# A change to a kernel

A Trainium2 kernel in raw Bass. Each change is traced through the code before it is run; then its result is given, and at the end why.

## The inputs

From the reference program:

~~~python
kernel_name = 'mk_metaformer_d2_conv_nhwc128_r4_13f1d5'
~~~

The reference program's inputs, by name, type and shape:

~~~text
x: float32 [1, 128, 128, 32]
L0_conv_mask: float32 [1, 128, 128]
L0_conv_ln1_w: float32 [32]
L0_conv_ln1_b: float32 [32]
L0_conv_pi_w: float32 [32, 32]
L0_conv_pi_b: float32 [32]
L0_conv_gi_w: float32 [32, 32]
L0_conv_gi_b: float32 [32]
L0_conv_ln2_w: float32 [16]
L0_conv_ln2_b: float32 [16]
L0_conv_po_w: float32 [16, 32]
L0_conv_po_b: float32 [32]
L0_conv_go_w: float32 [16, 32]
L0_conv_go_b: float32 [32]
L0_ffn_W: float32 [32, 32]
L0_ffn_V: float32 [32, 32]
L0_ffn_gamma: float32 [32]
L0_ffn_beta: float32 [32]
L1_conv_mask: float32 [1, 128, 128]
L1_conv_ln_in_w: float32 [32]
L1_conv_ln_in_b: float32 [32]
L1_conv_w_ap: float32 [32, 32]
L1_conv_b_ap: float32 [32]
L1_conv_w_ag: float32 [32, 32]
L1_conv_b_ag: float32 [32]
L1_conv_w_bp: float32 [32, 32]
L1_conv_b_bp: float32 [32]
L1_conv_w_bg: float32 [32, 32]
L1_conv_b_bg: float32 [32]
L1_conv_ln_out_w: float32 [32]
L1_conv_ln_out_b: float32 [32]
L1_conv_w_z: float32 [32, 32]
L1_conv_b_z: float32 [32]
L1_conv_w_g: float32 [32, 32]
L1_conv_b_g: float32 [32]
L1_ffn_router_w: float32 [32, 8]
L1_ffn_router_b: float32 [8]
L1_ffn_expert_w: float32 [8, 32, 32]
L1_ffn_expert_b: float32 [8, 32]
~~~

## The kernel

This version passes the check below. Parts that the changes do not touch are left out, as marked.

~~~python
from contextlib import ExitStack
import concourse.bass as bass
from concourse import mybir
ALU = mybir.AluOpType
ACT = mybir.ActivationFunctionType
AX = mybir.AxisListType
F32 = mybir.dt.float32
BF16 = mybir.dt.bfloat16
I32 = mybir.dt.int32
P = 128
C = 32
D2 = C // 2
S = P // C
TILES = P // S
HALF = P // 2
GROUP = 4
GROUPS = TILES // GROUP
BANK = 512
EXPERTS = 8
CHUNK = 16
NCHUNKS = P * P // CHUNK
FIRST = 4
SWEPT = CHUNK - FIRST
EPS_LN = 1e-5
EPS_C = 1e-6
STEPS = 16
POOL_SLOTS = 1
SAME = 2.0 ** -22
ROOT = float(0x5F3759DF)
CUBIC = 0.375
RAW = {"A": (0, 64), "C": (64, 192), "G": (192, 224), "Z": (224, 256), "R": (256, 264),
       "E": (264, 520), "W": (520, 552), "V": (552, 584), "gamma": (584, 585), "beta": (585, 586)}
NRAW = 586
RAW_O = (520, 584)
NROW = 584
LN_OF = {"A": 0, "C": 1, "G": 1, "Z": 2, "R": None, "E": None}
def build(nc, a, out):
    ctx = ExitStack()
    with ctx:
        def sb(name, shape, dt=F32):
            return ctx.enter_context(nc.sbuf_tensor(name, shape, dt))
        def sem(name):
            return ctx.enter_context(nc.semaphore(name))
# ... lines 44 to 49 left out
        xn = sb("xn", [P, 2, GROUP, P])
# ... lines 51 to 53 left out
        mask_c = sb("mask_c", [P, P])
        sums = sb("sums", [P, P])
        var = sb("var", [P, P])
        sd = sb("sd", [P, P])
        rstd = sb("rstd", [P, P])
# ... lines 59 to 118 left out
        ps = ctx.enter_context(nc.psum_tensor("ps", [P, 8 * BANK], F32))
        def bank(b, n=1):
            return ps[:, b * BANK:(b + n) * BANK]
# ... lines 122 to 154 left out
        f_prod = sem("f_prod")
        f_kept = sem("f_kept")
        s_step = [sem(f"s_step{st}") for st in range(2)]
        s_state = [sem(f"s_state{st}") for st in range(2)]
        r_step = [sem(f"r_step{st}") for st in range(2)]
        r_state = [sem(f"r_state{st}") for st in range(2)]
        ends_kept = sem("ends_kept")
        ends_again = sem("ends_again")
        flag_turned = sem("flag_turned")
        flag_set = sem("flag_set")
        y_turn = sem("y_turn")
        y_added = sem("y_added")
        d_logits = sem("d_logits")
        chosen = sem("chosen")
        d_exp = sem("d_exp")
        y_again = sem("y_again")
        halves = sem("halves")
        gate_ready = sem("gate_ready")
        gate_kept = sem("gate_kept")
        bn_act = sem("bn_act")
        bn_done = sem("bn_done")
        bn_var = sem("bn_var")
        block = ctx.enter_context(nc.Block())
        steps = [0]
        def chain(eng, ins):
            steps[0] += 1
            ins.then_inc(dve_step, 1)
            eng.wait_ge(dve_step, steps[0])
        class Norm:
            def __init__(self, name, chans, scale, eps):
                self.chans, self.scale, self.eps = chans, scale, eps
                self.squared = sem(name + "_squared")
                self.done = sem(name + "_done")
        QUARTERS = 4
        QT = P // QUARTERS
        def bcast(v, n):
            return v.unsqueeze(2).to_broadcast([P, v.shape[1], n])
        PIECES = ((0, 32), (32, 64), (64, 128))
        LAST = len(PIECES) - 1
        WHOLE = -1
        def piece(t, p):
            lo, hi = (0, P) if p == WHOLE else PIECES[p]
            return t[:, lo:hi]
        def quarter(t, q):
            return t[:, q * QT:(q + 1) * QT]
        def quarter_of(t, q, chans):
            return t[:, 0:P * chans].rearrange("p (j c) -> p j c", c=chans)[:, q * QT:(q + 1) * QT, :]
        def take_sum(dve, nm, src, q, ready):
            ready(q)
            dve.tensor_reduce(quarter(sums, q), quarter(src, q), AX.X, ALU.add)
        def take_square(act, nm, src, q, ready):
            ready(q)
            act.activation(quarter_of(squares, q, nm.chans), quarter(src, q), ACT.Square).then_inc(nm.squared, 1)
        def take_squares(dve, nm, q):
            dve.wait_ge(nm.squared, q + 1)
            return dve.tensor_reduce(quarter(var, q), quarter_of(squares, q, nm.chans), AX.X, ALU.add)
        def take_var(dve, nm, p):
            n = nm.chans
            chain(dve, dve.scalar_tensor_tensor(piece(newton, p), piece(sums, p), -nm.scale / (n * n), piece(sums, p),
                                                ALU.mult, ALU.mult))
            chain(dve, dve.scalar_tensor_tensor(piece(newton, p), piece(var, p), nm.scale / n, piece(newton, p),
                                                ALU.mult, ALU.add))
            chain(dve, dve.tensor_scalar(piece(sd, p), piece(newton, p), 0.0, nm.eps, ALU.max, ALU.add))
            take_rstd(dve, nm, p)
        def take_rstd(dve, nm, p):
            v, y, t = piece(sd, p), piece(rstd, p), piece(newton, p)
            chain(dve, dve.tensor_scalar(y.bitcast(I32), v.bitcast(I32), -0.5, ROOT, ALU.mult, ALU.add))
            chain(dve, dve.tensor_tensor(t, y, y, ALU.mult))
            chain(dve, dve.tensor_tensor(t, t, v, ALU.mult))
            chain(dve, dve.scalar_tensor_tensor(t, t, -10.0 / 3, t, ALU.add, ALU.mult))
            chain(dve, dve.scalar_tensor_tensor(y, t, 5.0, y, ALU.add, ALU.mult))
            chain(dve, dve.tensor_tensor(t, y, y, ALU.mult))
            chain(dve, dve.scalar_tensor_tensor(t, t, -0.5 * CUBIC ** 3, v, ALU.mult, ALU.mult))
            dve.scalar_tensor_tensor(y, t, 1.5 * CUBIC, y, ALU.add, ALU.mult).then_inc(nm.done, 1)
        def fused_dve(dve, nm, src, ready, scale, gate, meanwhile=None, late=None, after={}):
            def reduce(q):
                take_sum(dve, nm, src, q, ready)
                chain(dve, take_squares(dve, nm, q))
            reduce(0)
            if meanwhile:
                meanwhile()
            take_var(dve, nm, 0)
            dve.wait_ge(nm.done, 1)
            scale(0, 0, True)
            scale(1, 1, True)
            reduce(1)
            take_var(dve, nm, 1)
            dve.wait_ge(nm.done, 2)
            scale(2, 0, False)
            gate(0, 0, True)
            scale(3, 1, False)
            reduce(2)
            gate(1, 1, True)
            reduce(3)
            take_var(dve, nm, 2)
            dve.wait_ge(nm.done, 3)
            if after:
                for g in range(4, GROUPS + 2):
                    if g < GROUPS:
                        scale(g, g % 2, False)
                    gate(g - 2, g % 2, False)
                    if g - 2 in after:
                        after[g - 2]()
                return
            with dve.Fori(2, GROUPS // 2) as it:
                for b in range(2):
                    scale(2 * it + b, b, False)
                    gate(2 * it + b - 2, b, False)
            if late:
                late()
            gate(GROUPS - 2, 0, False)
            gate(GROUPS - 1, 1, False)
        def fused_pool(pool, nm, work):
            with pool.Fori(0, GROUPS // 2) as it:
                work(2 * it, 0, False)
                work(2 * it + 1, 1, False)
        def fused_act(act, nm, src, ready, copy, gate, after={}):
            take_square(act, nm, src, 0, ready)
            take_square(act, nm, src, 1, ready)
            copy(0, 0, True)
            take_square(act, nm, src, 2, ready)
            copy(1, 1, True)
            gate(0, 0, True)
            take_square(act, nm, src, 3, ready)
            copy(2, 0, False)
            gate(1, 1, True)
            copy(3, 1, False)
            gate(2, 0, False)
            for g in range(4, GROUPS):
                copy(g, g % 2, False)
                if g in after:
                    after[g]()
                gate(g - 1, (g - 1) % 2, False)
            gate(GROUPS - 1, 1, False)
        both = dict(scale=1.0 + EPS_LN, eps=EPS_LN * EPS_C)
# ... lines 290 to 292 left out
        n_c = Norm("nc", C, **both)
        n_z = Norm("nz", C, 1.0, EPS_LN)
        n_d = Norm("nd", C, 1.0, EPS_LN)
        def x_q(q):
            return x[:, q * QT:(q + 1) * QT, :]
        x_flat = x[:, :, :].rearrange("p j c -> p (j c)")
        prod_t = prod[:, :].rearrange("p (j c) -> p j c", c=C)
        pair_t = prod[:, 0:P * D2].rearrange("p (j c) -> p j c", c=D2)
        class Proj:
            def __init__(self, name):
                self.scaled = sem(name + "_scaled")
                self.turned = sem(name + "_turned")
                self.copied = sem(name + "_copied")
                self.projected = sem(name + "_projected")
                self.gates = sem(name + "_gates")
                self.masked = sem(name + "_masked")
                self.used = sem(name + "_used")
                self.added = sem(name + "_added")
        p_a, p_o, p_b, p_c, p_z, p_d = (Proj(n) for n in ("pa", "po", "pb", "pc", "pz", "pd"))
        def groups(eng, head, tail, last=True):
            head(0, 0, True)
            head(1, 1, True)
            tail(0, 0, True)
            with eng.Fori(1, GROUPS // 2) as it:
                head(2 * it, 0, False)
                tail(2 * it - 1, 1, False)
                head(2 * it + 1, 1, False)
                tail(2 * it, 0, False)
            tail(GROUPS - 1, 1, False)
        def groups_straight(eng, head, tail):
            for g in range(GROUPS):
                head(g, g % 2, g < 2)
                if g:
                    tail(g - 1, (g - 1) % 2, g - 1 < 2)
            tail(GROUPS - 1, 1, False)
        def groups_ahead(eng, head, tail):
            head(0, 0, True)
            head(1, 1, True)
# ... lines 331 to 340 left out
        def nothing(g, s, early):
            pass
        def scale_group(dve, pj, width, of):
            ntok = 16
            def f(g, s, early):
                if not early:
                    dve.wait_ge(pj.turned, g - 1)
                src = of[:, 0:P * width].rearrange("p (g t c) -> p g t c", t=ntok, c=width)
                r = rstd[:, :].rearrange("p (g t) -> p g t", t=ntok)
                dst = xn[:, s, :, :].rearrange("p a b -> p (a b)")[:, 0:ntok * width]
                rg = r[:, bass.ds(g, 1), :].rearrange("p a t -> p (a t)")
                dve.tensor_tensor(dst.rearrange("p (t c) -> p t c", c=width),
                                  src[:, bass.ds(g, 1), :, :].rearrange("p a t c -> p (a t) c"),
                                  bcast(rg, width), ALU.mult).then_inc(pj.scaled, 1)
            return f
        def turn_group(pe, pj, tiles=GROUP):
            def f(g, s, early):
                pe.wait_ge(pj.scaled, g + 1)
                if not early:
                    pe.wait_ge(pj.copied, g - 1)
                for t in range(tiles):
                    ins = pe.transpose(bank(s)[:, t * P:(t + 1) * P], xn[:, s, t, :], ident[:, :])
                ins.then_inc(pj.turned, 1)
            return f
        def copy_group(act, pj, tiles=GROUP):
            def f(g, s, early):
                act.wait_ge(pj.turned, g + 1)
                if not early:
                    act.wait_ge(pj.projected, g - 1)
                act.activation(xt[:, s, 0:tiles, :].rearrange("p a b -> p (a b)"),
                               bank(s)[:, 0:tiles * P], ACT.Copy).then_inc(pj.copied, 1)
            return f
        def row(v):
            return v.rearrange("(a n) -> a n", a=1)
        def col(v):
            return v.rearrange("(n a) -> n a", a=1)
        def weights_a():
            return [(lnv[:, 0:1], col(a["L0_conv_ln1_w"])),
                    (raw[0:C, 0:C], a["L0_conv_pi_w"]),
                    (raw[0:C, C:2 * C], a["L0_conv_gi_w"]),
                    (lnv[:, 1:2], col(a["L0_conv_ln1_b"])),
                    (raw[C:C + 1, 0:C], row(a["L0_conv_pi_b"])),
                    (raw[C:C + 1, C:2 * C], row(a["L0_conv_gi_b"]))]
# ... lines 384 to 407 left out
        def _(sp):
            def load_x(q):
                sp.dma_start(x_q(q), a["x"][0, :, q * QT:(q + 1) * QT, :]).then_inc(ld_x[q], 16)
            load_x(0)
            load_x(1)
            for dst, src in weights_a()[3:]:
                sp.dma_start(dst, src).then_inc(ld_a, 16)
            load_x(2)
            load_x(3)
            sp.dma_start(mask_a[:, :], a["L0_conv_mask"][0]).then_inc(ld_m, 16)
            for dst, src in weights():
                sp.dma_start(dst, src).then_inc(ld_w, 16)
            sp.dma_start(mask_c[:, :], a["L1_conv_mask"][0]).then_inc(ld_mc, 16)
            for g in range(GROUPS):
                sp.wait_ge(p_d.added, 4 * (g + 1))
                sp.dma_start(out[0, :, 16 * g:16 * g + 16, :], x[:, 16 * g:16 * g + 16, :]).then_inc(stored, 16)
            sp.wait_ge(stored, 16 * GROUPS)
        def split_rows(eng, chained, lo, hi):
            c = slice(lo, hi)
            chained(eng, eng.tensor_copy(b_hi[:, c], b_full[:, c]))
            chained(eng, eng.tensor_tensor(b_rest[:, c], b_full[:, c], b_hi[:, c], ALU.subtract))
            chained(eng, eng.tensor_copy(b_mid[:, c], b_rest[:, c]))
            chained(eng, eng.tensor_tensor(b_rest2[:, c], b_rest[:, c], b_mid[:, c], ALU.subtract))
            chained(eng, eng.tensor_scalar(rows[:, c], b_hi[:, c], third[:, 0:1], None, ALU.mult))
            chained(eng, eng.tensor_scalar(b_mid[:, c], b_mid[:, c], third[:, 1:2], None, ALU.mult))
            chained(eng, eng.tensor_scalar(b_rest2[:, c], b_rest2[:, c], third[:, 2:3], None, ALU.mult))
            chained(eng, eng.tensor_tensor(rows[:, c], rows[:, c], b_mid[:, c], ALU.add))
            chained(eng, eng.tensor_tensor(rows[:, c], rows[:, c], b_rest2[:, c], ALU.add))
        def block_diag(eng, dst, src, blk, nb, cols):
            return eng.tensor_tensor(dst, src.unsqueeze(1).to_broadcast([P, nb, cols]),
                                     blk[:, :].unsqueeze(2).to_broadcast([P, nb, cols]), ALU.mult)
        @block.gpsimd
        def _(pool):
            psteps = [0]
            def then(eng, ins):
                psteps[0] += 1
                ins.then_inc(pool_step, 1)
                eng.wait_ge(pool_step, psteps[0])
            def select(t, w, op, fill, base, mult, pattern):
                v = t[:, :].rearrange("p (a b) -> p a b", b=w) if w else t[:, :]
                return pool.affine_select(out=v, in_=v, compare_op=op, fill=fill, base=base,
                                          pattern=pattern, channel_multiplier=mult)
            pool.memset(blk4[:, :], 1.0)
            pool.memset(blk8[:, :], 1.0)
# ... lines 452 to 465 left out
            for e in range(EXPERTS):
                pool.memset(rank[:, e:e + 1], float(EXPERTS - e))
            def mask_gated(pj, msk, chans, per):
                def f(g, s, early):
                    n = 16 // per
                    if msk is mask_a:
                        pool.wait_ge(ld_m, 16)
                    for h in range(per):
                        pool.wait_ge(pj.used, per * g + h + 1)
                        m = msk[:, :].rearrange("p (g k) -> p g k", k=n)[:, bass.ds(per * g + h, 1), :]
                        v = gated[:, 0:chans, :].rearrange("p o (g k) -> p g o k", k=n)
                        v = v[:, bass.ds(per * g + h, 1), :, :].rearrange("p a o k -> p (a o) k")
                        pool.tensor_tensor(v, v, m.to_broadcast([P, chans, n]), ALU.mult).then_inc(pj.masked, 1)
                return f
# ... lines 480 to 487 left out
            def add_out(pj):
                def f(g, s, early):
                    pool.wait_ge(pj.used, g + 1)
                    v = x[:, :, :].rearrange("p (g t) c -> p g (t c)", t=16)[:, bass.ds(g, 1), :]
                    v = v.rearrange("p a n -> p (a n)")
                    pool.tensor_tensor(v, v, sg[:, s, :], ALU.add).then_inc(pj.added, 1)
                return f
            def mask_and_add(g, s, early):
                pool.wait_ge(p_o.used, g + 1)
                m = mask_a[:, :].rearrange("p (g t) -> p g t", t=16)[:, bass.ds(g, 1), :]
                v = sg[:, s, :].rearrange("p (t o) -> p t o", o=C)
                pool.tensor_tensor(v, v, bcast(m.rearrange("p a t -> p (a t)"), C),
                                   ALU.mult).then_inc(p_o.masked, 1)
                pool.wait_ge(p_o.masked, g + 1)
                add_out(p_o)(g, s, early)
            with pool.Fori(0, GROUPS // 2) as it:
                mask_and_add(2 * it, 0, False)
                mask_and_add(2 * it + 1, 1, False)
            pool.wait_ge(bn_dve, 4)
            split_rows(pool, then, 64, 520)
            for h in range(2):
                block_diag(pool, w_c[:, h, :, :], rep_w[:, 64 + 64 * h:128 + 64 * h], blk4, S, 2 * C)
            block_diag(pool, w_g[:, :, :], rep_w[:, 192:224], blk4, S, C)
            block_diag(pool, w_z[:, :, :], rep_w[:, 224:256], blk4, S, C)
            block_diag(pool, w_r[:, :, :], rep_w[:, 256:264], blk4, S, EXPERTS)
            then(pool, block_diag(pool, w_e[:, :, :], rep_w[:, 264:520], blk4, S, EXPERTS * C))
            pool.drain().then_inc(rest_built, 1)
            pool.wait_ge(ld_mc, 16)
            fused_pool(pool, n_c, mask_gated(p_c, mask_c, 2 * C, 2))
            fused_pool(pool, n_z, add_out(p_z))
            def scale_d(p):
                pool.wait_ge(n_d.done, p + 1)
                lo, hi = PIECES[p]
                for g in range(lo // 16, hi // 16):
                    scale_group(pool, p_d, C, x_flat)(g, g % 2, g < 2)
            for p in range(len(PIECES)):
                scale_d(p)
            def reduce_experts(u, s):
                m = mixed[:, s, :, :, :]
                n = EXPERTS // 2
                mine = m[:, S - POOL_SLOTS:S, :, :]
                pool.wait_ge(weighed, u + 1)
                pool.tensor_tensor(mine[:, :, 0:n, :], mine[:, :, 0:n, :], mine[:, :, n:2 * n, :],
                                   ALU.add).then_inc(halved, 1)
                pool.wait_ge(p_d.used, u + 1)
                for lvl in range(2):
                    pool.wait_ge(halved, 3 * u + lvl + 1)
                    n //= 2
                    pool.tensor_tensor(m[:, :, 0:n, :], m[:, :, 0:n, :], m[:, :, n:2 * n, :],
                                       ALU.add).then_inc(halved, 1)
                pool.wait_ge(halved, 3 * u + 3)
                v = x[:, :, :].rearrange("p (u t) c -> p u t c", t=S)[:, bass.ds(u, 1), :, :]
                v = v.rearrange("p a t c -> p (a t) c")
                pool.tensor_tensor(v, v, m[:, :, 0, :], ALU.add).then_inc(p_d.added, 1)
            with pool.Fori(0, TILES // 2) as it:
                reduce_experts(2 * it, 0)
                reduce_experts(2 * it + 1, 1)
        def flat(t, J):
            return t[:, bass.ds(J, 1), :].rearrange("p a i -> p (a i)") if not isinstance(J, int) else t[:, J, :]
        def sweep_pe(pe, stepped, state, base, first=False):
            def summed(st, k, b):
                return bank(2 + 2 * st + b)[:, 0:P]
            def step(k, b):
                for st in range(2):
                    pe.matmul(summed(st, k, b), w_bs[:, :], flat(x_cm, CHUNK * st + k), start=True,
                              stop=False, skip_group_check=True)
                for st in range(2):
                    pe.wait_ge(state[st], base + k)
                    pe.matmul(summed(st, k, b), v_t[:, :], flat(y_cm, CHUNK * st + k - 1), start=False,
                              stop=True, skip_group_check=True).then_inc(stepped[st], 1)
            if first:
                for st in range(2):
                    pe.matmul(summed(st, FIRST, FIRST % 2), w_bs[:, :], x_cm[:, CHUNK * st + FIRST, :],
                              start=True, stop=True, skip_group_check=True).then_inc(stepped[st], 1)
                begin = FIRST + 1
            else:
                pe.matmul(summed(0, 0, 0), w_bs[:, :], x_cm[:, 0, :], start=True, stop=False,
                          skip_group_check=True)
                pe.matmul(summed(0, 0, 0), v_next[:, :], ends[:, 1:P + 1], start=False, stop=False,
                          skip_group_check=True)
                pe.matmul(summed(0, 0, 0), v_wrap[:, :], ends[:, 0:P], start=False, stop=True,
                          skip_group_check=True).then_inc(stepped[0], 1)
                pe.matmul(summed(1, 0, 0), w_bs[:, :], x_cm[:, CHUNK, :], start=True, stop=False,
                          skip_group_check=True)
                pe.matmul(summed(1, 0, 0), v_t[:, :], ends[:, P + 1:2 * P + 1], start=False, stop=True,
                          skip_group_check=True).then_inc(stepped[1], 1)
                begin = 1
            for k in range(begin, begin + 3):
                step(k, k % 2)
            body = (CHUNK - begin - 3) // 2
            with pe.Fori(0, 2) as it:
                for k in range(body):
                    step(body * it + begin + 3 + k, (begin + 3 + k) % 2)
        def sweep_act(act, stepped, state, base, first=0):
            for k in range(first, CHUNK):
                for st in range(2):
                    act.wait_ge(stepped[st], base + k + 1)
                    act.activation(y_cm[:, CHUNK * st + k, :], bank(2 + 2 * st + k % 2)[:, 0:P],
                                   ACT.Sigmoid, bias=bn[:, 9:10]).then_inc(state[st], 1)
        def keep_ends(dve, signal):
            dve.tensor_copy(ends[:, 1:P + 1], y_cm[:, 2 * CHUNK - 1, :])
            dve.tensor_copy(ends[:, P + 1:2 * P + 1], y_cm[:, CHUNK - 1, :]).then_inc(signal, 1)
        def logits_at(q):
            return 0 if isinstance(q, int) and q == 0 else QUARTERS - q
        @block.tensor
        def _(pe):
            def repeat(dst, src, lhs, signal=None):
                ins = pe.matmul(dst, lhs, src, start=True, stop=True, skip_group_check=True)
                if signal:
                    ins.then_inc(signal, 1)
# ... lines 598 to 634 left out
                def f(g, s, early):
                    pe.wait_ge(pj.copied, g + 1)
                    if not early:
                        pe.wait_ge(pj.used, g - 1)
                    for h in range(2):
                        b = bank(2 + 2 * s + h)
                        bias_into(b, key)
                        for t in range(per):
                            n = BANK // per
                            ins = pe.matmul(b[:, t * n:(t + 1) * n], xt[:, s, per * h + t, :], mms,
                                            start=False, stop=(t == per - 1), skip_group_check=True)
                    ins.then_inc(pj.projected, 1)
# ... lines 647 to 703 left out
            def wx(g, s, early):
                pe.wait_ge(p_b.copied, g + 1)
                if not early:
                    pe.wait_ge(p_b.used, g - 1)
                v = x_cm.rearrange("p (g t) i -> p g (t i)", t=GROUP)[:, bass.ds(g, 1), :]
                pe.matmul(bank(2 + s), w_bt[:, :], v.rearrange("p a n -> p (a n)"), start=True,
                          stop=True).then_inc(p_b.projected, 1)
# ... lines 711 to 722 left out
            def turn_y(g):
                for t in range(GROUP):
                    ins = pe.transpose(bank(g)[:, t * P:(t + 1) * P], y_cm[:, GROUP * g + t, :], ident[:, :])
                return ins
            for st in range(2):
                pe.wait_ge(s_state[st], SWEPT + CHUNK)
            for g in (0, 1, 2):
                turn_y(g).then_inc(y_turn, 1)
            pe.wait_ge(ends_kept, 2)
            pe.transpose(bank(6)[0:1, 0:P], dmax[:, :], ident[:, :]).then_inc(flag_turned, 1)
            for g in (3, 4, 5, 7):
                turn_y(g).then_inc(y_turn, 1)
            pe.wait_ge(flag_set, 1)
            again = pe.value_load(flag_i[0:1, 0:1], min_val=0, max_val=1)
            with pe.If(again > 0):
# ... lines 738 to 742 left out
                for g in (0, 1, 2, 3, 4, 5, 7):
                    turn_y(g).then_inc(y_again, 1)
            turn_y(6).then_inc(y_turn, 1)
            pe.wait_ge(rest_built, 1)
            def project_c(g, s, early):
                pe.wait_ge(p_c.copied, g + 1)
                bias_into(bank(6 + s), "G")
                gv = bank(6 + s).rearrange("p (h r t n) -> p h t r n", h=2, r=2, t=2)
# ... lines 751 to 755 left out
                for h in range(2):
                    if not (early and s == 0):
                        pe.wait_ge(p_c.used, 2 * g + h - 1)
                    bias_halves((bank(2 + 2 * h), bank(3 + 2 * h)), "C")
                    for t in range(2):
                        for r in range(2):
                            rs = slice(HALF * r, HALF * r + HALF)
                            d = bank(2 + 2 * h + r).rearrange("p (h t n) -> p h t n", h=2, t=2)[:, :, t, :]
                            ins = pe.matmul(d, xt[rs, s, 2 * h + t, :],
                                            w_c[rs, :, 2 * r:2 * r + 2, :].rearrange("p h s c -> p h (s c)"),
                                            start=False, stop=(t == 1), skip_group_check=True)
                    ins.then_inc(halves, 1)
            groups(pe, turn_group(pe, p_c), project_c)
            pe.wait_ge(p_c.masked, 2 * GROUPS)
            def c_products(q):
                b = bank(4 + q % 2)
                pe.wait_ge(f_copy_a, q + 1)
                pe.wait_ge(f_copy_v, q + 1)
                if q >= 2:
                    pe.wait_ge(f_kept, q - 1)
                for t in range(4):
                    ins = pe.matmul(b[:, t * P:(t + 1) * P], gated_t[:, 4 * q + t, :],
                                    gated_t[:, C + 4 * q + t, :], start=True, stop=True, skip_group_check=True)
                ins.then_inc(f_prod, 1)
            for q in range(8):
# ... lines 781 to 792 left out
            def project_z(g, s, early):
                pe.wait_ge(p_z.copied, g + 1)
                if not early:
                    pe.wait_ge(p_z.used, g - 1)
                bias_into(bank(2 + s), "Z")
                for t in range(GROUP):
                    ins = pe.matmul(bank(2 + s)[:, t * P:(t + 1) * P], xt[:, s, t, :],
                                    w_z[:, :, :].rearrange("p s c -> p (s c)"), start=False,
                                    stop=(t == 3), skip_group_check=True)
                ins.then_inc(p_z.projected, 1)
# ... lines 803 to 820 left out
            def experts(u):
                s = u % 2
                if u >= 2:
                    pe.wait_ge(weighed, u - 1)
                bias_halves((bank(4 + 2 * s), bank(5 + 2 * s)), "E")
                for r in range(2):
                    rs = slice(HALF * r, HALF * r + HALF)
                    ins = pe.matmul(bank(4 + 2 * s + r), xd[rs, u, :],
                                    w_e[rs, 2 * r:2 * r + 2, :].rearrange("p s n -> p (s n)"),
                                    start=False, stop=True, skip_group_check=True)
                ins.then_inc(p_d.projected, 1)
# ... lines 832 to 842 left out
        def _(act):
            for dst, src in weights_a()[:3]:
                act.dma_start(dst, src).then_inc(ld_a, 16)
            def gates(pj, nbank):
                def f(g, s, early):
                    act.wait_ge(pj.projected, g + 1)
                    if not early:
                        act.wait_ge(gates_free[pj], g - 1)
                    v = bank(2 + 2 * s, 2).rearrange("p (t h n) -> p t h n", h=2, n=nbank)[:, :, 1, :]
                    act.activation(sg[:, s, :].rearrange("p (t n) -> p t n", n=nbank), v,
                                   ACT.Sigmoid).then_inc(pj.gates, 1)
                return f
            def gates_o(g, s, early):
                act.wait_ge(p_o.projected, g + 1)
                if not early:
                    act.wait_ge(p_o.added, g - 1)
                v = bank(2 + 2 * s, 2).rearrange("p (r h t n) -> p r h t n", r=2, h=2, t=2)[:, :, 1, :, :]
                act.activation(sg[:, s, :].rearrange("p (t r n) -> p r t n", t=2, r=2), v,
                               ACT.Sigmoid).then_inc(p_o.gates, 1)
            gates_free = {p_a: p_a.used}
            def x_loaded(p):
                act.wait_ge(ld_x[p], 16)
            fused_act(act, n_a, x, x_loaded, copy_group(act, p_a), gates(p_a, P))
            def keep_weights():
                act.wait_ge(w_repeated, 1)
                act.activation(rep_w[:, :], bank(6, 2)[:, 0:NRAW + 2 * C], ACT.Copy)
                act.activation(b_full[:, 520:584], bank(7)[:, 256:320], ACT.Copy)
                act.activation(b_full[:, 64:520], bank(0)[:, 0:456], ACT.Copy).then_inc(w_kept, 1)
            keep_weights()
            for n, q in enumerate((0, 2)):
                act.wait_ge(e_turn, q + 1)
                act.activation(gated_t[:, 4 * q:4 * q + 4, :].rearrange("p a b -> p (a b)"),
                               bank(q + 1), ACT.Copy).then_inc(e_copy_a, 1)
            for n in range(2):
                act.wait_ge(e_prod, n + 1)
                b = 2 - 2 * n
                act.activation(pair_t[:, :, 4 * b:4 * b + 4],
                               bank(4 + b).rearrange("p (d j) -> p j d", j=P), ACT.Copy).then_inc(pair_a, 1)
            def pair_ready(p):
                if p == 0:
                    act.wait_ge(pair_a, 2)
                    act.wait_ge(pair_v, 2)
            def x_summed(q):
                act.wait_ge(p_o.added, 2 * (q + 1))
# ... lines 887 to 889 left out
            def keep_wv():
                act.wait_ge(wv_turned, 1)
                act.activation(w_bt[:, :], bank(6)[:, 0:P], ACT.Copy)
                act.activation(v_t[:, :], bank(6)[:, P:2 * P], ACT.Copy)
                act.activation(v_next[:, C:P], bank(6)[:, P:2 * P - C], ACT.Copy)
                act.activation(v_wrap[P - C:P, 0:C], bank(6)[P - C:P, 2 * P - C:2 * P],
                               ACT.Copy).then_inc(wv_kept, 1)
            for q in range(2, QUARTERS):
                take_square(act, n_b, x, q, x_summed)
            keep_wv()
            def copy_b(g, s, early):
                act.wait_ge(p_b.turned, g + 1)
                v = x_cm.rearrange("p (g t) i -> p g (t i)", t=GROUP)[:, bass.ds(g, 1), :]
                act.activation(v.rearrange("p a n -> p (a n)"), bank(s), ACT.Copy).then_inc(p_b.copied, 1)
            groups_straight(act, copy_b, nothing)
            act.wait_ge(bn_var, 1)
# ... lines 906 to 916 left out
            def copy_c(g, s, early):
                act.wait_ge(p_c.turned, g + 1)
                if not early:
                    act.wait_ge(halves, 2 * g - 2)
                act.activation(xt[:, s, :, :].rearrange("p a b -> p (a b)"), bank(s),
                               ACT.Copy).then_inc(p_c.copied, 1)
            def gates_c(g, s, early):
                act.wait_ge(gate_ready, g + 1)
                v = out_gate[:, :, :].rearrange("p (g t) c -> p g (t c)", t=16)[:, bass.ds(g, 1), :]
                act.activation(v.rearrange("p a n -> p (a n)"), bank(6 + s), ACT.Sigmoid)\
                   .then_inc(gate_kept, 1)
                for h in range(2):
                    act.wait_ge(halves, 2 * g + h + 1)
                    if not (early and s == 0):
                        act.wait_ge(p_c.used, 2 * g + h - 1)
                    v = bank(2 + 2 * h, 2).rearrange("p (r h n) -> p r h n", h=2, n=2 * P)[:, :, 0, :]
                    act.activation(sg[:, h, :].rearrange("p (r n) -> p r n", n=2 * P), v,
                                   ACT.Sigmoid).then_inc(p_c.gates, 1)
            def y_summed(p):
                act.wait_ge(y_added, p + 1)
            fused_act(act, n_c, x, y_summed, copy_c, gates_c)
            def keep(q):
                act.wait_ge(f_prod, q + 1)
                act.activation(prod_t[:, :, 4 * q:4 * q + 4],
                               bank(4 + q % 2).rearrange("p (c j) -> p j c", j=P), ACT.Copy).then_inc(f_kept, 1)
            for q in range(8):
                act.wait_ge(f_turn, q + 1)
                act.activation(gated_t[:, 4 * q:4 * q + 4, :].rearrange("p a b -> p (a b)"), bank(q % 2),
                               ACT.Copy).then_inc(f_copy_a, 1)
                if q:
                    keep(q - 1)
            keep(7)
            def prod_ready(p):
                if p == 0:
                    act.wait_ge(f_kept, 8)
            def z_summed(p):
                act.wait_ge(p_z.added, 2 * (p + 1))
# ... lines 954 to 956 left out
            def copy_d(g, s, early):
                act.wait_ge(p_d.turned, g + 1)
                v = xd.rearrange("p (g t) i -> p g (t i)", t=GROUP)[:, bass.ds(g, 1), :]
                act.activation(v.rearrange("p a n -> p (a n)"), bank(s), ACT.Copy).then_inc(p_d.copied, 1)
            def exp_d(q):
                act.wait_ge(chosen, STEPS * q + 2)
                act.activation(pr[:, q * QT:(q + 1) * QT, :], lg[:, q * QT:(q + 1) * QT, :],
                               ACT.Exp).then_inc(d_exp, 1)
# ... lines 965 to 977 left out
        def _(dve):
# ... lines 979 to 987 left out
            def ln_weights(lo, hi, n):
                dve.tensor_copy(lhs_b[0:C, n, :], lnv[:, 2 * n + 1:2 * n + 2].to_broadcast([C, P]))
                return dve.tensor_scalar(raw_s[:, lo:hi], raw[0:C, lo:hi], lnv[:, 2 * n:2 * n + 1], None,
                                         ALU.mult)
            def x_ready(p):
                dve.wait_ge(ld_x[p], 16)
                if p == 0:
                    dve.wait_ge(ld_a, 16 * len(weights_a()))
                    ln_weights(0, 64, 0).then_inc(a_scaled, 1)
            def build_a():
                dve.wait_ge(a_repeated, 2)
                dve.wait_ge(consts, 1)
                for h in range(2):
                    block_diag(dve, w_a[:, h, :, :], bank(6)[:, C * h:C * (h + 1)], blk4, S, C)
                dve.tensor_scalar(avg4[:, :], bank(7)[:, 0:P], 1.0 / S, None, ALU.mult)
                chain(dve, dve.tensor_copy(b_full[:, 0:64], bank(6)[:, 64:128]))
                split_rows(dve, chain, 0, 64)
                dve.tensor_copy(rows_a[:, :, :, :], rows[:, 0:64].rearrange("p (h o) -> p h o", h=2)
                                .unsqueeze(2).to_broadcast([P, 2, S, C])).then_inc(a_built, 1)
            def gate_a(g, s, early):
                dve.wait_ge(p_a.gates, g + 1)
                v = bank(2 + 2 * s, 2).rearrange("p (u h s o) -> p u h s o", u=4, h=2, s=S)[:, :, 0, :, :]
                o = gated[:, 0:C, :].rearrange("p o (g k) -> p g k o", k=16)[:, bass.ds(g, 1), :, :]
                o = o.rearrange("p a (u s) o -> p (a u) s o", s=S)
                dve.tensor_tensor(o, v, sg[:, s, :].rearrange("p (u s o) -> p u s o", u=4, s=S),
                                  ALU.mult).then_inc(p_a.used, 1)
# ... lines 1014 to 1035 left out
            def pair_ready(p):
                if p == 0:
                    dve.wait_ge(pair_a, 2)
                    dve.wait_ge(pair_v, 2)
            def gate_o(g, s, early):
                dve.wait_ge(p_o.gates, g + 1)
                v = bank(2 + 2 * s, 2).rearrange("p (r h t n) -> p r h t n", r=2, h=2, t=2)[:, :, 0, :, :]
                w = sg[:, s, :].rearrange("p (t r n) -> p r t n", t=2, r=2)
                dve.tensor_tensor(w, v, w, ALU.mult).then_inc(p_o.used, 1)
            def x_added(q):
                dve.wait_ge(p_o.added, 2 * (q + 1))
            def whole_b(q):
                take_sum(dve, n_b, x, q, x_added)
                return take_squares(dve, n_b, q)
# ... lines 1050 to 1057 left out
            take_var(dve, n_b, WHOLE)
            dve.wait_ge(n_b.done, 1)
            def scale_b(g, s, early):
                if not early:
                    dve.wait_ge(p_b.turned, g - 1)
                src = x_flat.rearrange("p (s g t c) -> p g s t c", s=S, t=GROUP, c=C)
                r = rstd[:, :].rearrange("p (s g t) -> p g s t", s=S, t=GROUP)
                src = src[:, bass.ds(g, 1), :, :, :].rearrange("p a s t c -> p (a s) t c")
                r = r[:, bass.ds(g, 1), :, :].rearrange("p a s t -> p (a s) t")
                dve.tensor_tensor(xn[:, s, :, :].rearrange("p t (s c) -> p s t c", s=S), src,
                                  r.unsqueeze(3).to_broadcast([P, S, GROUP, C]), ALU.mult)\
                   .then_inc(p_b.scaled, 1)
            def stats_b(g, s, early):
                dve.wait_ge(p_b.projected, g + 1)
                dve.bn_stats(bst[:, bass.ds(g, 1), :].rearrange("p a n -> p (a n)"), bank(2 + s)).then_inc(p_b.used, 1)
            groups_ahead(dve, scale_b, stats_b)
            dve.wait_ge(w_kept, 1)
# ... lines 1075 to 1079 left out
            chain(dve, dve.tensor_tensor(bn[:, 1:2], bn[:, 1:2], bn[:, 1:2], ALU.mult))
            dve.tensor_tensor(bn[:, 2:3], mv[:, 1:2], bn[:, 1:2], ALU.add).then_inc(bn_dve, 1)
            dve.wait_ge(bn_pe, 2)
            dve.tensor_scalar(bn[:, 3:4], bank(4)[:, 0:1], EPS_LN, None, ALU.add).then_inc(bn_var, 1)
            dve.wait_ge(bn_act, 1)
            chain(dve, dve.reciprocal(bn[:, 5:6], bn[:, 4:5]))
# ... lines 1086 to 1105 left out
            chain(dve, dve.tensor_reduce(flag[:, 0:1], bank(6)[0:1, 0:P], AX.X, ALU.max))
            chain(dve, dve.tensor_scalar(flag[:, 1:2], flag[:, 0:1], SAME, None, ALU.is_gt))
            dve.tensor_copy(flag_i[:, :], flag[:, 1:2]).then_inc(flag_set, 1)
            dve.wait_ge(flag_set, 1)
            again = dve.value_load(flag_i[0:1, 0:1], min_val=0, max_val=1)
            with dve.If(again > 0):
                keep_ends(dve, ends_again)
                with dve.Fori(1, NCHUNKS - 1) as n:
                    for st in range(2):
                        dve.wait_ge(r_state[st], n * CHUNK)
                    keep_ends(dve, ends_again)
                dve.wait_ge(y_again, GROUPS - 1)
            def add_y(q):
                dve.wait_ge(y_turn, GROUPS)
                v = ps[:, :].rearrange("p (k s c) -> p s k c", s=S, c=C)[:, q, :, :]
                dve.tensor_tensor(x_q(q), x_q(q), v, ALU.add).then_inc(y_added, 1)
                dve.wait_ge(y_added, q + 1)
            def y_ready(p):
                if p == 0:
                    for n in range(QUARTERS):
                        add_y(n)
            def gate_c(g, s, early):
                for h in range(2):
                    dve.wait_ge(p_c.gates, 2 * g + h + 1)
                    v = bank(2 + 2 * h, 2).rearrange("p (u h s o) -> p u h s o", u=2, h=2, s=S)[:, :, 1, :, :]
                    o = gated[:, :, :].rearrange("p o (g k) -> p g k o", k=8)[:, bass.ds(2 * g + h, 1), :, :]
                    o = o.rearrange("p a (u s) o -> p (a u) s o", s=S)
                    dve.tensor_tensor(o, v, sg[:, h, :].rearrange("p (u s o) -> p u s o", u=2, s=S),
                                      ALU.mult).then_inc(p_c.used, 1)
            def scale_c(g, s, early):
                if not early:
                    dve.wait_ge(p_c.turned, g - 1)
                src = x_flat.rearrange("p (g t c) -> p g t c", t=16, c=C)[:, bass.ds(g, 1), :, :]
                src = src.rearrange("p a t c -> p (a t) c")
                rg = rstd[:, :].rearrange("p (g t) -> p g t", t=16)[:, bass.ds(g, 1), :]
                rg = rg.rearrange("p a t -> p (a t)")
                for h in range(2):
                    dst = xn[:, s, 2 * h:2 * h + 2, :].rearrange("p t (r n) -> p r t n", r=2)
                    ins = dve.tensor_tensor(dst.rearrange("p r t (s c) -> p r t s c", c=C),
                                            src[:, 8 * h:8 * h + 8, :]
                                            .rearrange("p (r t s) c -> p r t s c", r=2, t=2),
                                            bcast(rg[:, 8 * h:8 * h + 8], C)
                                            .rearrange("p (r t s) c -> p r t s c", r=2, t=2), ALU.mult)
                ins.then_inc(p_c.scaled, 1)
            fused_dve(dve, n_c, x, y_ready, scale_c, gate_c)
            for q in range(8):
                dve.wait_ge(f_turn, q + 1)
                dve.tensor_copy(gated_t[:, C + 4 * q:C + 4 * q + 4, :].rearrange("p a b -> p (a b)"),
                                bank(2 + q % 2)).then_inc(f_copy_v, 1)
            def gate_z(g, s, early):
                dve.wait_ge(p_z.projected, g + 1)
                if not early:
                    dve.wait_ge(p_z.added, g - 1)
                v = out_gate[:, :, :].rearrange("p (g t) c -> p g (t c)", t=16)[:, bass.ds(g, 1), :]
                dve.tensor_tensor(sg[:, s, :], bank(2 + s), v.rearrange("p a n -> p (a n)"),
                                  ALU.mult).then_inc(p_z.used, 1)
            def z_added(p):
                dve.wait_ge(p_z.added, 2 * (p + 1))
            fused_dve(dve, n_z, prod_t, lambda p: dve.wait_ge(f_kept, 8), scale_group(dve, p_z, C, prod), gate_z,
                      after={3: lambda: take_sum(dve, n_d, x, 0, z_added),
                             4: lambda: chain(dve, take_squares(dve, n_d, 0)),
# ... lines 1167 to 1172 left out
            def choose(q, n):
                def of(t):
                    return t.rearrange("p (q j) e -> p q j e", q=QUARTERS)[:, bass.ds(q, 1), :, :]\
                        .rearrange("p a j e -> p (a j) e")
                def small(m):
                    return red[:, m, :].rearrange("p (q j) -> p q j", q=QUARTERS)[:, bass.ds(q, 1), :]\
                        .rearrange("p a j -> p (a j)")
                def each(m):
                    return bcast(small(m), EXPERTS)
# ... lines 1182 to 1184 left out
                if n == 0:
                    dve.wait_ge(d_logits, 1 if isinstance(q, int) and q == 0 else QUARTERS)
                else:
                    dve.wait_ge(chosen, STEPS * q + n)
# ... lines 1189 to 1223 left out
            def weigh(u, s, early):
                dve.wait_ge(p_d.projected, u + 1)
                if not early:
                    dve.wait_ge(p_d.added, u - 1)
                w = wgt[:, :, :].rearrange("p (u s) e -> p u (s e)", s=S)[:, bass.ds(u, 1), :]
                w = w.rearrange("p a n -> p (a n)")
                dve.tensor_tensor(mixed[:, s, :, :, :].rearrange("p s e c -> p (s e) c"),
                                  bank(4 + 2 * s, 2).rearrange("p (n c) -> p n c", c=C),
                                  w.unsqueeze(2).to_broadcast([P, S * EXPERTS, C]), ALU.mult)\
                   .then_inc(weighed, 1)
            def first_sum(u, s):
                dve.wait_ge(weighed, u + 1)
                m = mixed[:, s, 0:S - POOL_SLOTS, :, :]
                h = EXPERTS // 2
                dve.tensor_tensor(m[:, :, 0:h, :], m[:, :, 0:h, :], m[:, :, h:EXPERTS, :],
                                  ALU.add).then_inc(p_d.used, 1)
            def weigh_quarter(q, first, last):
                for v in range(TILES // QUARTERS):
                    u = TILES // QUARTERS * q + v
                    weigh(u, v % 2, first and v < 2)
                    if not last:
                        choose(q + 1, 2 * v)
                    first_sum(u, v % 2)
                    if not last:
                        choose(q + 1, 2 * v + 1)
# ... lines 1249 to 1257 left out
_INS = ["x", "L0_conv_mask", "L0_conv_ln1_w", "L0_conv_ln1_b", "L0_conv_pi_w", "L0_conv_pi_b", "L0_conv_gi_w",
# ... lines 1259 to 1264 left out
def kernel(**inputs):
# ... lines 1266 to 1271 left out
    for name in _INS:
        v = _np.ascontiguousarray(inputs[name])
        arrays[f"in_{name}_dram"] = v
        args[name] = nc.dram_tensor(f"in_{name}_dram", v.shape, _mybir.dt.from_np(v.dtype),
                                    kind="ExternalInput").ap()
    out = nc.dram_tensor("out_0_dram", (1, P, P, C), _mybir.dt.float32, kind="ExternalOutput").ap()
# ... lines 1278 to 1281 left out
~~~

## The check

Each version is built for the chip and then run in the instruction-level simulator with its race detector on. The run must end, and the outputs must be finite and agree with the reference within bounds. A version can fail by a data race, a semaphore race, a deadlock, NaN or inf, wrong values, a read of memory that it has not written, or a refusal by the build. The simulator fills memory that was never written with NaN and refuses most reads of bytes that still belong to an earlier tile.

## Change 1, to the kernel above

~~~diff
--- before.py
+++ after.py
@@ -164,6 +164,8 @@
         flag_set = sem("flag_set")
         y_turn = sem("y_turn")
         y_added = sem("y_added")
+        y_kept = sem("y_kept")
+        y_pooled = sem("y_pooled")
         d_logits = sem("d_logits")
         chosen = sem("chosen")
         d_exp = sem("d_exp")
@@ -353,6 +355,23 @@
                                   src[:, bass.ds(g, 1), :, :].rearrange("p a t c -> p (a t) c"),
                                   bcast(rg, width), ALU.mult).then_inc(pj.scaled, 1)
             return f
+        def scale_halves(eng):
+            def f(g, s, early):
+                if not early:
+                    eng.wait_ge(p_c.turned, g - 1)
+                src = x_flat.rearrange("p (g t c) -> p g t c", t=16, c=C)[:, bass.ds(g, 1), :, :]
+                src = src.rearrange("p a t c -> p (a t) c")
+                rg = rstd[:, :].rearrange("p (g t) -> p g t", t=16)[:, bass.ds(g, 1), :]
+                rg = rg.rearrange("p a t -> p (a t)")
+                for h in range(2):
+                    dst = xn[:, s, 2 * h:2 * h + 2, :].rearrange("p t (r n) -> p r t n", r=2)
+                    ins = eng.tensor_tensor(dst.rearrange("p r t (s c) -> p r t s c", c=C),
+                                            src[:, 8 * h:8 * h + 8, :]
+                                            .rearrange("p (r t s) c -> p r t s c", r=2, t=2),
+                                            bcast(rg[:, 8 * h:8 * h + 8], C)
+                                            .rearrange("p (r t s) c -> p r t s c", r=2, t=2), ALU.mult)
+                ins.then_inc(p_c.scaled, 1)
+            return f
         def turn_group(pe, pj, tiles=GROUP):
             def f(g, s, early):
                 pe.wait_ge(pj.scaled, g + 1)
@@ -513,7 +532,22 @@
             then(pool, block_diag(pool, w_e[:, :, :], rep_w[:, 264:520], blk4, S, EXPERTS * C))
             pool.drain().then_inc(rest_built, 1)
             pool.wait_ge(ld_mc, 16)
-            fused_pool(pool, n_c, mask_gated(p_c, mask_c, 2 * C, 2))
+            mask_of_c = mask_gated(p_c, mask_c, 2 * C, 2)
+            scale_late = scale_halves(pool)
+            for q in (2, 3):
+                pool.wait_ge(y_kept, q - 1)
+                pool.tensor_tensor(x_q(q), x_q(q), quarter(prod_t, q), ALU.add).then_inc(y_pooled, 1)
+            pool.wait_ge(n_c.done, 2)
+            scale_late(2, 0, False)
+            scale_late(3, 1, False)
+            mask_of_c(0, 0, True)
+            mask_of_c(1, 1, True)
+            pool.wait_ge(n_c.done, 3)
+            for g in range(4, GROUPS):
+                scale_late(g, g % 2, False)
+                mask_of_c(g - 2, g % 2, False)
+            mask_of_c(GROUPS - 2, 0, False)
+            mask_of_c(GROUPS - 1, 1, False)
             fused_pool(pool, n_z, add_out(p_z))
             def scale_d(p):
                 pool.wait_ge(n_d.done, p + 1)
@@ -544,6 +578,8 @@
                 reduce_experts(2 * it + 1, 1)
         def flat(t, J):
             return t[:, bass.ds(J, 1), :].rearrange("p a i -> p (a i)") if not isinstance(J, int) else t[:, J, :]
+        def y_quarter(q):
+            return ps[:, :].rearrange("p (k s c) -> p s k c", s=S, c=C)[:, q, :, :]
         def sweep_pe(pe, stepped, state, base, first=False):
             def summed(st, k, b):
                 return bank(2 + 2 * st + b)[:, 0:P]
@@ -765,6 +801,7 @@
                                             w_c[rs, :, 2 * r:2 * r + 2, :].rearrange("p h s c -> p h (s c)"),
                                             start=False, stop=(t == 1), skip_group_check=True)
                     ins.then_inc(halves, 1)
+            pe.wait_ge(y_kept, 2)
             groups(pe, turn_group(pe, p_c), project_c)
             pe.wait_ge(p_c.masked, 2 * GROUPS)
             def c_products(q):
@@ -933,7 +970,14 @@
                     act.activation(sg[:, h, :].rearrange("p (r n) -> p r n", n=2 * P), v,
                                    ACT.Sigmoid).then_inc(p_c.gates, 1)
             def y_summed(p):
-                act.wait_ge(y_added, p + 1)
+                if p < 2:
+                    act.wait_ge(y_added, p + 1)
+                else:
+                    act.wait_ge(y_pooled, p - 1)
+            act.wait_ge(y_turn, GROUPS)
+            for q in (2, 3):
+                act.activation(quarter(prod_t, q),
+                               y_quarter(q), ACT.Copy).then_inc(y_kept, 1)
             fused_act(act, n_c, x, y_summed, copy_c, gates_c)
             def keep(q):
                 act.wait_ge(f_prod, q + 1)
@@ -1117,13 +1161,8 @@
                 dve.wait_ge(y_again, GROUPS - 1)
             def add_y(q):
                 dve.wait_ge(y_turn, GROUPS)
-                v = ps[:, :].rearrange("p (k s c) -> p s k c", s=S, c=C)[:, q, :, :]
-                dve.tensor_tensor(x_q(q), x_q(q), v, ALU.add).then_inc(y_added, 1)
+                dve.tensor_tensor(x_q(q), x_q(q), y_quarter(q), ALU.add).then_inc(y_added, 1)
                 dve.wait_ge(y_added, q + 1)
-            def y_ready(p):
-                if p == 0:
-                    for n in range(QUARTERS):
-                        add_y(n)
             def gate_c(g, s, early):
                 for h in range(2):
                     dve.wait_ge(p_c.gates, 2 * g + h + 1)
@@ -1132,22 +1171,30 @@
                     o = o.rearrange("p a (u s) o -> p (a u) s o", s=S)
                     dve.tensor_tensor(o, v, sg[:, h, :].rearrange("p (u s o) -> p u s o", u=2, s=S),
                                       ALU.mult).then_inc(p_c.used, 1)
-            def scale_c(g, s, early):
-                if not early:
-                    dve.wait_ge(p_c.turned, g - 1)
-                src = x_flat.rearrange("p (g t c) -> p g t c", t=16, c=C)[:, bass.ds(g, 1), :, :]
-                src = src.rearrange("p a t c -> p (a t) c")
-                rg = rstd[:, :].rearrange("p (g t) -> p g t", t=16)[:, bass.ds(g, 1), :]
-                rg = rg.rearrange("p a t -> p (a t)")
-                for h in range(2):
-                    dst = xn[:, s, 2 * h:2 * h + 2, :].rearrange("p t (r n) -> p r t n", r=2)
-                    ins = dve.tensor_tensor(dst.rearrange("p r t (s c) -> p r t s c", c=C),
-                                            src[:, 8 * h:8 * h + 8, :]
-                                            .rearrange("p (r t s) c -> p r t s c", r=2, t=2),
-                                            bcast(rg[:, 8 * h:8 * h + 8], C)
-                                            .rearrange("p (r t s) c -> p r t s c", r=2, t=2), ALU.mult)
-                ins.then_inc(p_c.scaled, 1)
-            fused_dve(dve, n_c, x, y_ready, scale_c, gate_c)
+            scale_c = scale_halves(dve)
+            def sum_c(q):
+                dve.tensor_reduce(quarter(sums, q), x_q(q), AX.X, ALU.add)
+            add_y(0)
+            add_y(1)
+            sum_c(0)
+            chain(dve, take_squares(dve, n_c, 0))
+            take_var(dve, n_c, 0)
+            dve.wait_ge(n_c.done, 1)
+            scale_c(0, 0, True)
+            scale_c(1, 1, True)
+            sum_c(1)
+            chain(dve, take_squares(dve, n_c, 1))
+            take_var(dve, n_c, 1)
+            gate_c(0, 0, True)
+            dve.wait_ge(y_pooled, 2)
+            sum_c(2)
+            take_squares(dve, n_c, 2)
+            gate_c(1, 1, True)
+            sum_c(3)
+            chain(dve, take_squares(dve, n_c, 3))
+            take_var(dve, n_c, 2)
+            for g in range(2, GROUPS):
+                gate_c(g, g % 2, False)
             for q in range(8):
                 dve.wait_ge(f_turn, q + 1)
                 dve.tensor_copy(gated_t[:, C + 4 * q:C + 4 * q + 4, :].rearrange("p a b -> p (a b)"),
~~~

### Trace

1. The diff in order.
   - New semaphores `y_kept`, `y_pooled`.
   - `scale_halves(eng)`: the old `scale_c` body for any engine. It touches `x`, `rstd`, `xn`, `p_c.turned`, `p_c.scaled`.
   - Pool: `fused_pool` for c becomes two adds into `x_q(2)`, `x_q(3)` from `prod_t`, then c scales for groups 2 to 7 mixed with masks.
   - `y_quarter(q)`: a view over all of `ps`.
   - PE: `pe.wait_ge(y_kept, 2)` before `groups` of c.
   - ACT: copies `y_quarter(2)`, `y_quarter(3)` into `prod_t`; `y_summed` splits between `y_added` and `y_pooled`.
   - DVE: only `add_y(0)`, `add_y(1)`; the fused c schedule is written out, with scales for groups 0 and 1 only.

2. Names and shapes. `y_quarter` is defined after the gpsimd body, which does not use it, and before `@block.tensor`, so ACT and DVE find it. TILES is 32 and GROUPS is 8. The view splits 4096 columns as k=32, s=4, c=32, so `[:, q]` is [P, 32, 32] with a step of 128. `quarter(prod_t, q)` is also [P, 32, 32]. Token 32q+k pairs with s=q, exactly as the old `add_y` did. The Pool operands `x`, `prod_t`, `xn`, `rstd` are all SBUF; Pool never receives a PSUM operand. The scale operands keep the shapes DVE used. In `xn`, (s c) is contiguous, leaving r, t and one run, and Pool already takes a broadcast `rstd` in `scale_group`.

3. Are the y transposes complete when ACT copies? `act.wait_ge(y_turn, GROUPS)` needs 8: three, then four, then `turn_y(6)`. The `again` branch redoes the others before `turn_y(6)`. The Trainium skill's TensorE page says matmuls start and complete in program order, so count 8 covers the repeated transposes too. DVE's `y_again` wait is not needed on ACT.

4. Can PE overwrite y early? DVE's `scale_c(0, 0, True)` follows both `add_y` calls, each ending in `dve.wait_ge(y_added, q + 1)`. PE's first transpose waits for `p_c.scaled` 1, covering DVE's reads. ACT's reads are covered by `pe.wait_ge(y_kept, 2)`. No PE write to banks 0 to 7 in this stage precedes both.

5. Do ACT and DVE collide in PSUM? Both start at `y_turn` 8. `add_y(0)` reads columns with s=0 in all eight banks, while ACT reads s=2 in the same banks. Nothing orders the two reads. The PSUM page states that on the chip even two reads of one bank × quadrant by different engines raise a collision and can return wrong data. As a memory race this pair holds no write, and the columns are disjoint. Whether the simulator's detector counts read against read as a bank conflict is not shown by printed lines. This stays open as the main risk.

6. Is `prod` free for ACT? Its earlier reader is the o stage through `pair_t`, long before; the b stage, the sweeps and `y_turn` follow through waits. The next writer is `keep`, on `f_prod`, behind `pe.wait_ge(p_c.masked, 2 * GROUPS)`. Pool's adds are already complete by then: ACT itself waits `y_pooled` 2 in `y_summed(3)`.

7. The Pool adds. q=2 waits `y_kept` 1, q=3 waits 2: the increments of the two copies in order. Earlier readers of `x_q(2)`, such as `scale_b` on DVE, precede `y_turn` through `p_b.scaled` and PE. Among the new readers are ACT's squares (`y_pooled` 1, then 2) and DVE's `sum_c(2)` after `dve.wait_ge(y_pooled, 2)`; both are covered.

8. Pool scales. Groups 2 and 3 are tokens 32 to 63, piece 1 of `rstd`, after `n_c.done` 2. Their `x` is quarter 1, added by DVE well before that increment. Groups 4 to 7 are tokens 64 to 127, piece 2, after `n_c.done` 3. Their `x` was written by Pool itself; the GPSIMD page warns that Pool order is no barrier between cores. Here partitions match, and `n_c.done` 3 comes after DVE waited for `y_pooled` 2, so completion is also established by semaphore.

9. `xn` slots and the two engines that raise `p_c.scaled`. DVE fills slots 0 and 1, counts 1 and 2. Pool's g=2 reuses slot 0 after `p_c.turned` 1, g=3 slot 1 after 2, g=7 slot 1 after 6. Could Pool's increment stand in for DVE's second? Pool first waits `n_c.done` 2, raised at the end of `take_var(dve, n_c, 1)`, which sits behind `scale_c(1)` and many chained DVE waits on a FIFO queue. So `scaled` is 2 already. PE's wait for 2 cannot be met by Pool.

10. DVE dependences. `add_y(0)`, `add_y(1)` wait for their own completion before `sum_c`. `sum_c(0)` is followed by a chained reduce, then `take_var` 0. The wait `n_c.done` 1 precedes the scales that read `rstd`. After `take_var` 1 the wait for 2 is gone, but no DVE instruction now reads piece 1 of `rstd`; Pool does, behind its own wait. `take_squares(dve, n_c, 2)` is unchained, writing `var` 64 to 95. Does `take_var` 2 read it too early? `gate_c(1)` and `chain(dve, take_squares(dve, n_c, 3))` lie between, and that last wait covers the earlier FIFO work. `newton` and `sd` pieces are disjoint between calls 1 and 2.

11. Deadlock, first trips. ACT: copies, squares 0 and 1 (`y_added` 1, 2), `copy(0)` (`turned` 1), square 2 (`y_pooled` 1), `copy(1)` (`turned` 2), gates 0, square 3, `copy(2)`, gates 1. PE: heads 0 and 1, tail 0, head 2, tail 1. DVE's `gate_c(0)` needs gates 2 from tail 0; nothing there needs Pool's masks. Head 2 needs `scaled` 3, which Pool issues after `done` 2 and `turned` 1, before any mask. PE tail 1 wants `p_c.used` 1 and 2, both from `gate_c(0)`. `gate_c(1)` then needs ACT's gates 1, which sit behind `copy(2)`, satisfied by head 2. So `take_var` 2 and `done` 3 are reached.

12. Middle trip, g=4. Pool's masks 0 and 1 need `used` 4, from `gate_c(1)`. `scale_late(4)` needs `turned` 3. ACT's `copy(4)` needs `scaled` 5, just given. Mask 2 needs `used` 6, from ACT's gates 2, which come before `copy(4)`. Then scale 5 needs `turned` 4. The pattern holds: scale g depends only on gates g-3 or earlier, and mask g-2 on gates that precede `copy(g)`. Last trip: scale 7 gives `scaled` 8, masks 5, 6, 7 raise `p_c.masked` to 16, matching PE's wait.

13. Next stage. DVE's n_z overwrites `rstd` after `f_kept` 8, which lies behind `p_c.masked` 16, behind all Pool scales. DVE's new writes to `xn` are also behind them. `project_c` is partly left out; its printed waits on `copied` and `used` are what step 11 relied on.

14. Weighing. Data, counts and schedule close. The riskiest new access is ACT's copy of `y_quarter(2)` beside DVE's `add_y(0)` in the same banks. Its overwrite hazard is closed by `pe.wait_ge(y_kept, 2)`, while the read-read overlap is left to how strictly the detector treats banks. With no write in the pair, a pass is the likelier forecast, and a bank conflict is the alternative.

Verdict before the run: it passes the check (chance of passing: 66 in 100).

### Result

The version failed with a data race.

~~~text
PsumBankConflict: PSUM bank conflict (core 0): Activation READ(ps) and the earlier DVE READ(ps) both use PSUM bank 0, partitions 0-31, and nothing orders them: the earlier instruction is DVE instruction #213 and engine Activation is only synchronized with DVE instructions through #212.
Prior Instruction I-3039 : DVE TensorTensor wait:S[y_turn]>=8 out=[dt.float32@x_set:[[4096, 128], [1, 1024]]] in=[dt.float32@x_set:[[4096, 128], [1, 1024]], dt.float32@ps_set:[[4096, 128], [128, 32], [1, 32]]] op=AluOpType.add  update:S[y_added]++1
Current Instruction I-2329 : ACT Activation wait:S[y_turn]>=8 out=[dt.float32@prod_set+2048:[[4096, 128], [1, 1024]]] in=[dt.float32@ps_set+64:[[4096, 128], [128, 32], [1, 32]], 0, 1, 0] func=ActivationFunctionType.Copy  update:S[y_kept]++1
~~~

## Trying a fix

Step 5 of the trace found this fault: ACT I-2329, the `y_kept` copy of `y_quarter(2)`, and DVE I-3039 in `add_y` read bank 0, partitions 0-31, with only `y_turn` 8 before both. ACT must wait for both DVE adds, `y_added` 2.

~~~diff
--- before.py
+++ after.py
@@ -976,4 +976,5 @@
                     act.wait_ge(y_pooled, p - 1)
             act.wait_ge(y_turn, GROUPS)
+            act.wait_ge(y_added, 2)
             for q in (2, 3):
                 act.activation(quarter(prod_t, q),
~~~

Both DVE reads of `ps` complete before either ACT copy starts. DVE's next printed read of PSUM, in `gate_c(0)`, comes after ACT's gates, and PE writes only after `y_kept` 2. No deadlock arises, since `add_y` needs nothing from ACT, and `y_added` reaches exactly 2. The remaining risk is a second fault hidden so far in the new Pool scales, the shared `p_c.scaled`, or an alias of `prod` in left-out lines; none shows in the printed code. Chance of passing: 83 in 100.

The patched version passed the check.

The run confirms that ordering ACT's two copies behind both DVE adds clears the conflict, and that the rest of the change passes the check; the patched version was not run on a chip. The patch cures the fault. It gives up the overlap of ACT's copies with DVE's adds, while the Pool adds and scales stay. Letting DVE's adds wait for `y_kept` 2 would be another place to mend.

## Why change 1 failed

Two engines need an order on a shared PSUM bank × quadrant, even for two reads of disjoint columns; the message and the Trainium skill's PSUM page both give this rule. Before the change DVE alone read this `ps` view, in its own queue order. On a chip, that page measured overlapping ScalarE and VectorE reads as `PSUM_COLLISION`, with mostly wrong data for the colliding readers.

The trace in hindsight. Step 5 found the exact pair and even cited the read-against-read collision, then declined to close: "As a memory race this pair holds no write" and "This stays open as the main risk." Step 14 turned that into a pass with "With no write in the pair, a pass is the likelier forecast." Both lean on the ordinary race rule, in which two reads are harmless, while the skill's rule guards by bank × quadrant, not by address or by write.

The printed code sufficed to find the missing order. The change put only `act.wait_ge(y_turn, GROUPS)` ahead of ACT's copies, the same condition as DVE's, and 32 steps of 128 columns touch banks 0 to 7 in both views.

Step 4 checked only PE overwriting y, which was sound but not the deciding hazard. Steps 9, 11 and 12 agree with the printed waits. The failing run stopped at the conflict and could not test them; the patched version ran to the end and is consistent with them.

To carry over. When a change gives an engine a new PSUM access, such as part of an evacuation, list the banks and quadrants each strided view touches. Any two accesses by different engines to one bank × quadrant need an order that semaphores enforce, directly or through a chain of waits, reads against reads included.
